# A change to a kernel

A Trainium2 kernel in raw Bass. Each change is traced through the code before it is run; then its result is given, and at the end why.

## The inputs

From the reference program:

~~~python
kernel_name = 'mk_recurrent_d1_jaxref_r4_18acc3'
_drawn_inputs = setup_inputs
def setup_inputs(seed: int=0):
    np.random.seed(seed)
    _w = jnp.asarray
    def _L0_attn_setup():
        import jax, jax.numpy as jnp
        import numpy as np
        B, T, V, D = (4, 512, 512, 128)
        key = jax.random.key(seed)
        ks = jax.random.split(key, 8)
        x = jax.random.normal(ks[0], (B, T, V), dtype=jnp.float32)
        Wq = 0.02 * jax.random.normal(ks[1], (V, D), dtype=jnp.float32)
        Wk = 0.02 * jax.random.normal(ks[2], (3, V, D), dtype=jnp.float32)
        Wv = 0.02 * jax.random.normal(ks[3], (3, V, D), dtype=jnp.float32)
        Wo = 0.02 * jax.random.normal(ks[4], (D, V), dtype=jnp.float32)
        Wg = 0.02 * jax.random.normal(ks[5], (V, 3), dtype=jnp.float32)
        decay_logits = jnp.array([0.0, 3.0, 5.0], dtype=jnp.float32)
        out_scale = jnp.float32(0.1)
        return {'x': x, 'Wq': Wq, 'Wk': Wk, 'Wv': Wv, 'Wo': Wo, 'Wg': Wg, 'decay_logits': decay_logits, 'out_scale': out_scale}
    _L0_attn_in = _L0_attn_setup()
    def _L0_ffn_setup():
        import jax, jax.numpy as jnp
        import numpy as np
        HIDDEN = 512
        INTER = 1376
        LUT_SIZE = 16
        def _ghost_linear(x, idx, lut):
            w = lut[idx]
            return jnp.einsum('bsh,oh->bso', x, w)
        key = jax.random.key(seed)
        k_x, k_lut, k_g, k_u, k_d = jax.random.split(key, 5)
        x = jax.random.normal(k_x, (2, 1024, HIDDEN), dtype=jnp.float32)
        lut = jax.random.normal(k_lut, (LUT_SIZE,), dtype=jnp.float32) * 0.02
        gate_idx = jax.random.randint(k_g, (INTER, HIDDEN), 0, LUT_SIZE, dtype=jnp.int32)
        up_idx = jax.random.randint(k_u, (INTER, HIDDEN), 0, LUT_SIZE, dtype=jnp.int32)
        down_idx = jax.random.randint(k_d, (HIDDEN, INTER), 0, LUT_SIZE, dtype=jnp.int32)
        return {'x': x, 'lut': lut, 'gate_idx': gate_idx, 'up_idx': up_idx, 'down_idx': down_idx}
    _L0_ffn_in = _L0_ffn_setup()
    _d = {'L0_attn_x': _L0_attn_in['x'], 'L0_attn_Wq': _L0_attn_in['Wq'], 'L0_attn_Wk': _L0_attn_in['Wk'], 'L0_attn_Wv': _L0_attn_in['Wv'], 'L0_attn_Wo': _L0_attn_in['Wo'], 'L0_attn_Wg': _L0_attn_in['Wg'], 'L0_attn_decay_logits': _L0_attn_in['decay_logits'], 'L0_attn_out_scale': _L0_attn_in['out_scale'], 'L0_ffn_lut': _L0_ffn_in['lut'], 'L0_ffn_gate_idx': _L0_ffn_in['gate_idx'], 'L0_ffn_up_idx': _L0_ffn_in['up_idx'], 'L0_ffn_down_idx': _L0_ffn_in['down_idx']}
    _x0 = _d['L0_attn_x']
    _d['L0_attn_x'] = jax.random.normal(jax.random.fold_in(jax.random.key(seed), 1), (8, 1024, 512), dtype=_x0.dtype)
    del _x0
    return _d
def setup_inputs(seed=0):
    import zlib
    import numpy as np
    out = dict(_drawn_inputs(seed))
    spreads = {}
    factors = {}
    for name, (base, spread) in spreads.items():
        noise = np.random.default_rng([zlib.crc32(name.encode()), seed]).standard_normal(out[name].shape)
        drawn = base * np.exp(spread * noise) if base else spread * noise
        out[name] = jnp.asarray(drawn.astype(out[name].dtype))
    for name, factor in factors.items():
        out[name] = (out[name] * factor).astype(out[name].dtype)
    return out
~~~

## The kernel

This version passes the check below. Parts that the changes do not touch are left out, as marked.

~~~python
from contextlib import ExitStack
import concourse.bass as bass
from concourse import mybir
ALU = mybir.AluOpType
ACT = mybir.ActivationFunctionType
AX = mybir.AxisListType
F32 = mybir.dt.float32
F16 = mybir.dt.float16
I32 = mybir.dt.int32
P = 128
BANK = 512
GT = 4
GRP = GT * P
# ... lines 14 to 20 left out
QP = -14
SP = -16
HP = -(7 + 2 * WP + XP)
def attention_ffn_kernel(nc, x, idx, lut, wq, wk, wv, wo, wg, decay_logits, out_scale, out):
    NTOK, V = x.shape
    D = wq.shape[1]
    NH = wk.shape[0]
    KC = V // P
    F = 1376
    FC = -(-F // P)
    FM = [min(P, F - m * P) for m in range(FC)]
    T = 1024
# ... lines 33 to 38 left out
    HALF = GRP // 2
    HV = V // 2
    NSET = -(-FC // 2)
    NP = 7
    NPG = NSET * NP
    MS = [[m for m in (2 * s, 2 * s + 1) if m < FC] for s in range(NSET)]
    MW = [P * len(ms) for ms in MS]
# ... lines 46 to 55 stand in the diff
    NSLOT = -(-ND // 2)
    NSEQ = NPG + NE * NSLOT
    RING = 2 * NP
    assert FC == 2 * ND + 1 and GPB * NSEQ % RING == 0
# ... lines 60 to 69 stand in the diff
    NDIR = 5
    UNITS = [("down", b) for b in range(whole, whole + NDIR)]
    SETS = [5, 2, 3, 4, 1, 0]
# ... lines 73 to 81 left out
    NU = len(UNITS)
# ... lines 83 to 104 left out
    PIECES, MIDDLE = {}, {}
# ... lines 106 to 120 left out
    for k, (bank, chain, other) in CHAIN.items():
# ... lines 122 to 131 left out
    LATE = 3
    ORDERED = [piece for u in range(NU + LATE) for piece in MIDDLE.get(u, []) + PIECES.get(u, [])]
# ... lines 134 to 141 left out
    before = {}
    for n, (s, op, part) in enumerate(ORDERED):
        BUSY[s, op, part] = before.get(bank_of(s, op), 0)
        before[bank_of(s, op)] = n + 1
# ... lines 146 to 175 left out
    with ExitStack() as ctx:
        def sb(name, shape, dt):
            return ctx.enter_context(nc.sbuf_tensor(name, shape, dt))
        def ps(name, dt=F32):
            return ctx.enter_context(nc.psum_tensor(name, [P, BANK], dt))
# ... lines 181 to 188 stand in the diff
        x_next = sb("x_next", [P, GT, V], F32)
        x_out = sb("x_out", [P, GT, V], F32)
        xp = sb("xp", [P, 2, V], F32)
        xhat_half = sb("xhat_half", [P, GT, 2, V], F16)
        xt = sb("xt", [P, 2, 2 * KC, GRP], F16)
# ... lines 194 to 196 left out
        chalf = sb("chalf", [P, 2, 2, 4 * HV], F16)
# ... lines 198 to 224 left out
        fade_v = sb("fade_v", [P, NH], F32)
        nhalf = sb("nhalf", [P, GT], F32)
        WO, LUT = 4, 5
# ... lines 228 to 245 left out
        logit = sb("logit", [P, GT, NH], F32)
# ... lines 247 to 263 left out
        eye4 = mask[:, 0].rearrange("p (q c) -> p q c", q=CG)
        HB = 2 * ND * NE * HALF * 2
# ... lines 266 to 277 stand in the diff
            return at[k].bitcast(F16).rearrange("p (s j c) -> p s j c", s=2, **dims)
        h = at["h"].bitcast(F16).rearrange("p (a s e t) -> p a s e t", a=2, s=ND, e=NE)
        qk_hi, qk_lo = (halves("qk", j=1 + NH)[:, s] for s in range(2))
        v_hi, v_lo = (halves("v", j=GT)[:, s] for s in range(2))
        vb_hi, vb_lo = (halves("vb", j=GT)[:, s] for s in range(2))
        ht = at["vb"].bitcast(F16)[:, HD:HD + 2 * GRP].rearrange("p (a t) -> p a t", a=2)
        cb = at["cb"].rearrange("p (b m t) -> p b m t", b=6, m=2)
        XC, YC, ZC, SC = (cb[:, 0], cb[:, 1]), cb[:, 2], cb[:, 3], (cb[:, 4], cb[:, 5])
        C11, P5, C12, C22, C21 = cb[:, 0], cb[:, 2], cb[:, 3], cb[:, 4], cb[:, 1]
# ... lines 287 to 310 stand in the diff
                 xhat_half[:, :, :, :].rearrange("p t a (b c) -> p (t a) b c", b=2)]
        a21 = tt[:, 0:2].rearrange("p c v -> p (c v)").bitcast(F16).rearrange("p (s c) -> p s c", s=2)
        n_ix = CG * BANK // 2
        spare = x_out[:, :, :].rearrange("p t v -> p (t v)")
        codes = [spare[:, n:n + n_ix].bitcast(F16).rearrange("p (q c) -> p q c", q=CG) for n in (0, n_ix)]
        for half in (xt[:, 1].rearrange("p k t -> p (k t)"), chalf[:, :, :, :].rearrange("p a s v -> p (a s v)")):
            codes += [half[:, n:n + CG * BANK].rearrange("p (q c) -> p q c", q=CG) for n in (0, CG * BANK)]
# ... lines 318 to 324 stand in the diff
        s_xn = sem("next_x_in")
        s_xo = sem("x_to_add_in")
# ... lines 327 to 343 left out
        s_scale = sem("scales_ready")
# ... lines 345 to 349 left out
        s_ahi = sem("a_hi_ready")
        s_alo = sem("a_lo_ready")
# ... lines 352 to 355 left out
        s_sum = sem("sum_stored")
        s_wr = [[sem(f"block_written{par}_{p}") for p in range(NP)] for par in range(2)]
        s_dwr = [sem(f"down_blocks_written{k}") for k in range(ND)]
# ... lines 359 to 364 left out
        s_xhi = sem("xhat_hi_ready")
        s_xlo = sem("xhat_lo_ready")
        s_xt = [sem(f"xt_in{t}") for t in range(GT)]
# ... lines 368 to 373 left out
        s_qkl = sem("qk_lo_ready")
        s_pv = sem("v_in_psum")
        s_v = sem("v_hi_ready")
        s_vl = sem("v_lo_ready")
        s_lg = sem("logits_ready")
        s_vb = sem("vb_ready")
        s_vbh = sem("vb_hi_ready")
        s_vbl = sem("vb_lo_ready")
# ... lines 382 to 385 left out
        s_pr = sem("probs_ready")
# ... lines 387 to 389 left out
        s_mix = sem("gated_ready")
# ... lines 391 to 393 left out
        s_st = sem("state_ready")
        s_bl = [sem(f"blend_in{t}") for t in range(GT)]
        s_go = sem("transposes_let_go")
        s_pp = sem("product_in_psum")
        s_e1 = sem("first_copied")
        s_u2 = sem("u2_ready")
        s_u4 = sem("u4_ready")
        s_c22 = sem("c22_ready")
        s_c12 = sem("c12_ready")
        s_c21 = sem("c21_ready")
        s_sg1 = sem("silu1_ready")
# ... lines 405 to 417 left out
        s_ca = sem("down_block_added")
        s_z = sem("attn_ready")
        s_pso = sem("attn_in_psum")
        s_g = sem("g_ready")
        s_y1 = sem("product_ready")
        s_yr = sem("y_ready")
        x_v = x.rearrange("(n t p) v -> n p t v", t=GT, p=P)
        out_v = out.rearrange("(n t p) v -> n p t v", t=GT, p=P)
        f_up = scale_up[:, :].bitcast(F32)
        f_down = scale_down[:, :].bitcast(F32)
# ... lines 428 to 433 left out
        UPDATE = {9: 0, 18: 1, 30: 2}
        ROWS1 = {16: 0, 27: 1}
# ... lines 436 to 442 stand in the diff
        NMIX = 2 * NH
        NRS = 8
        NTT = 4
        NHS = 4
        MATS = [0, 1, 2, 3, WO]
        SQUARE_AT = {17: 0, 18: 1, 19: 2, 20: 3, 21: WO}
        HIGH_AT = {25: 0, 26: 1, 27: 2, 28: 3, 29: WO}
        LOW_AT = {29: 0, 30: 1, 31: 2, 32: 3, 33: WO}
        SCALES_AT = 26
# ... lines 452 to 466 stand in the diff
            return i * GPB + (GPB - 1 - g)
        def width(s):
# ... lines 469 to 482 left out
        block = ctx.enter_context(nc.Block())
        @block.sync
        def _(sp):
# ... lines 486 to 510 left out
            def transpose(dst, src, done):
                sp.sem_inc(s_go, 1)
                sp.dma_start_transpose(dst, src).then_inc(done, 16)
# ... lines 514 to 520 stand in the diff
                    sp.wait_ge(s_cast_down[u[1] - whole - NDIR], 16)
                elif u[0] == "ends":
# ... lines 523 to 627 left out
        def _(pool):
# ... lines 629 to 694 left out
            def heads(ap):
                return ap.rearrange("p (h c) -> p h c", h=NH)
            def group(i, g, last, ahead):
                gi = i * GPB + g
                def low1(s):
                    pool.wait_ge(s_hh1, gi * NSET + s + 1)
                    if s == ND:
                        M = FM[FC - 1]
# ... lines 703 to 706 left out
                def low2(s):
                    pool.wait_ge(s_hh2, gi * NSET + s + 1)
                    if s == ND:
                        M = FM[FC - 1]
# ... lines 711 to 718 left out
                def h_sums2(s):
                    c0 = (gi * ND + s) * NHS
# ... lines 721 to 730 left out
                def fade(n):
# ... lines 732 to 734 left out
                    pool.wait_ge(s_st, gi * GT + n + 1)
                    G_.tensor_tensor(heads(faded[:, :]), heads(state[:, :]),
                                     fade_tile[:, :].unsqueeze(2).broadcast_to([P, NH, P]), ALU.mult).then_inc(s_fade, 1)
                def finish(n):
                    block, t0, v0 = ((C11, 2, 0), (C12, 2, HV), (C22, 0, HV), (C21, 0, 0))[n]
                    to = x_out[:, t0:t0 + 2, v0:v0 + HV]
                    if n == 0:
                        pool.wait_ge(s_xo, 16 * GT * (gi + 1))
# ... lines 743 to 749 stand in the diff
                def x_sums(pair):
                    c0 = (gi * 2 + 2 + pair) * NTT
                    b11, b21 = xp[:, 0, 0:HV], xp[:, 0, HV:V]
                    b12, b22 = xp[:, 1, 0:HV], xp[:, 1, HV:V]
                    pool.wait_ge(s_xh, gi * GT + GT + 2 * pair + 2)
                    G_.tensor_tensor(tt[:, T1], b12, b11, ALU.subtract).then_inc(s_tt, 1)
                    G_.tensor_tensor(tt[:, T3], b22, b12, ALU.subtract).then_inc(s_tt, 1)
                    pool.wait_ge(s_tt, c0 + 1)
# ... lines 758 to 804 left out
        def _(act):
            act.sem_inc(s_g, FREE)
            act.sem_inc(s_z, FREE)
            def copy(dst, src, **kw):
# ... lines 809 to 817 stand in the diff
                if n == WO:
# ... lines 819 to 831 left out
            def store(b):
# ... lines 833 to 840 left out
                else:
# ... lines 842 to 844 left out
                    for n, op in enumerate(ops):
                        if op == A21:
                            if s != SETS[0]:
                                prev = SETS[SETS.index(s) - 1]
# ... lines 849 to 852 left out
            def store_sum(s, op, part):
                act.wait_ge(s_psum, NTH[s, op, part] + 1)
                bank = B[bank_of(s, op)]
# ... lines 856 to 867 left out
                elif s not in SETS:
                    copy(held(s, op, part), bank[:, 0:HV]).then_inc(s_sum, 1)
                else:
                    if part == 0 and EARLY[s]:
                        act.wait_ge(s_wr[s % 2][op], 16 * EARLY[s])
                    copy(held(s, op, part), bank[:, 0:width(s)]).then_inc(s_sum, 1)
            for b in range(NU + LATE):
                for piece in MIDDLE.get(b, ()):
                    store_sum(*piece)
# ... lines 877 to 883 stand in the diff
                    square(SQUARE_AT[b])
                if b in HIGH_AT:
# ... lines 886 to 891 stand in the diff
                gi = i * GPB + g
                if g == 0:
                    copy(warm[:, :], dlog[:, 0:1])
                def x_sums_high(pair):
                    act.wait_ge(s_tt, (gi * 2 + 3 + pair) * NTT)
# ... lines 897 to 902 stand in the diff
                    act.wait_ge(s_pp, made(gi, s, 0))
                    if s == QK:
                        if gi:
# ... lines 906 to 915 stand in the diff
                def qk_high(n):
                    done = ((s_c22, of_set(gi, QK) + 1), (s_pp, made(gi, QK, 4)), (s_c12, of_set(gi, QK) + 1),
                            (s_c21, of_set(gi, QK) + 1))[n]
                    block, j0, t0 = QKB[n]
                    act.wait_ge(*done)
                    if n == 0:
                        act.wait_ge(s_y1, gi * GT + GT)
                    if j0 == 0:
                        copy(q32[:, t0:t0 + HALF], block[:, 0], scale=2.0 ** QP).then_inc(s_q32, 1)
                    copy(qk_hi[:, j0:j0 + 2, t0:t0 + HALF], block, scale=2.0 ** QP).then_inc(s_qk, 1)
# ... lines 926 to 947 stand in the diff
                    q, (M, w) = gi * NSET + s, shape(s)
                    act.wait_ge(s_c12, of_set(gi, s) + 1)
                    nc.scalar.activation(YB[s][0:M, 0:w], YB[s][0:M, 0:w], ACT.Silu,
                                         scale=f_down[0:M, LUT:LUT + 1]).then_inc(s_sg2, 1)
                def high1(s):
                    act.wait_ge(s_h1, gi * NSET + s + 1)
                    if s == ND:
                        M = FM[FC - 1]
# ... lines 956 to 958 left out
                def high2(s):
                    act.wait_ge(s_h2, gi * NSET + s + 1)
                    if s == ND:
                        M = FM[FC - 1]
# ... lines 963 to 996 left out
                def partial(n):
                    to, bank, e = ((C11, 1, E11), (P5, 2, ET1), (C12, 1, EN2), (C22, 1, ET3))[n]
# ... lines 999 to 1005 left out
                def silu_out(n):
                    if n == GT - 1:
                        act.wait_ge(s_pf, gi * 4 + 4)
                        act.wait_ge(s_hl1, gi * NSET + NSET + 2 * FREE)
                        src, dst = FB[1][:, :], C21.rearrange("p m t -> p (m t)")
                    else:
                        act.wait_ge(s_ca, gi * GT + (1, 3, 4)[n] + FREE)
                        src = dst = (C11, C12, C22)[n]
# ... lines 1014 to 1023 stand in the diff
                    x_sums_high(1)
# ... lines 1025 to 1038 left out
        def _(dve):
# ... lines 1040 to 1045 left out
            def step(ins):
                init[0] += 1
                ins.then_inc(s_init, 1)
                dve.wait_ge(s_init, init[0])
# ... lines 1050 to 1091 left out
            def low_part(n, order):
                dve.wait_ge(s_ahi, order + 1)
                if n == WO:
                    src, dst, hi = wo32[:, :], wo_lo[:, :], wo_hi[:, :]
                else:
                    cut = slice(*PARTS[n])
# ... lines 1098 to 1103 stand in the diff
                ins = V_.tensor_scalar(code[:, j:j + 1], pquad[:, :], float(CG * j), None, ALU.add)
                ins.then_inc(s_init, 1)
# ... lines 1106 to 1137 left out
            for b in range(NU + 1):
# ... lines 1139 to 1165 left out
                if b == SCALES_AT:
                    dve.wait_ge(s_sum, NTH["squares", 0, 0] + 1)
                    exponents(gsum[:, :], slice(0, LUT), 40.0, 200.0)
                    shifted(scale_up[:, 0:LUT], up_e[:, 0:LUT], s_scale)
                    down_exponents(slice(0, LUT), FP)
# ... lines 1171 to 1189 stand in the diff
                V_.tensor_scalar(oscale[:, :], oscale[:, :], f_down[:, n:n + 1], 2.0 ** OP[m], ALU.mult,
                                 ALU.mult).then_inc(s_osc, 1)
                dve.wait_ge(s_osc, m + 1)
            dve.wait_ge(s_pow, 3)
            V_.tensor_scalar(fade_q[:, :], fade_t[:, :], 2.0 ** SP, None, ALU.mult).then_inc(s_osc, 1)
            V_.tensor_scalar(fade_v[:, :], fade_s[:, :], 2.0 ** QP, None, ALU.mult).then_inc(s_osc, 1)
            dve.wait_ge(s_osc, 6)
            def heads(ap):
                return ap.rearrange("p (h c) -> p h c", h=NH)
            def spread(col):
                return col[:, :].unsqueeze(2).broadcast_to([P, NH, P])
# ... lines 1201 to 1207 stand in the diff
            def softmax_out(gi):
                n0 = gi * NSM
                dve.wait_ge(s_exp, gi + 1)
                V_.tensor_reduce(lsum[:, :], lexp[:, :, :], AX.X, ALU.add).then_inc(s_sm, 1)
                dve.wait_ge(s_sm, n0 + 3)
                V_.reciprocal(lrs[:, :], lsum[:, :]).then_inc(s_sm, 1)
                dve.wait_ge(s_sm, n0 + 4)
# ... lines 1215 to 1218 left out
            def mix(gi, g, n):
                t = DOWN[n]
                c0 = (gi * GT + n + 1) * NMIX
# ... lines 1222 to 1275 left out
            def update_state(i, g, n):
                if n == GT - 1 and g == GPB - 1:
                    dve.wait_ge(s_pat, (i * GPB + g) * GT + n + 1)
                    V_.memset(state[:, :], 0.0).then_inc(s_st, 1)
# ... lines 1280 to 1283 left out
                V_.tensor_tensor(state[:, :], B[0][:, 0:HD], faded[:, :], ALU.add).then_inc(s_st, 1)
            def group(i, g, last, ahead):
# ... lines 1286 to 1291 stand in the diff
                    xc = XB[s][0:M, 0:w]
                    dve.wait_ge(s_e1, of_set(gi, s) + 1)
                    dve.wait_ge(s_pp, made(gi, s, 1))
                    V_.tensor_tensor(xc, xc, pair(1, s), ALU.subtract).then_inc(s_u2, 1)
                def u4(s):
                    q, (M, w) = gi * NSET + s, shape(s)
                    dve.wait_ge(s_u2, of_set(gi, s) + 1)
                    if s == 0:
                        dve.wait_ge(s_yr, gi * GT + FREE)
                    elif 0 < s < ND:
                        dve.wait_ge(s_h2, q)
                    dve.wait_ge(s_pp, made(gi, s, 2))
                    V_.tensor_tensor(YB[s][0:M, 0:w], pair(3, s), XB[s][0:M, 0:w], ALU.add).then_inc(s_u4, 1)
                def c22(s):
                    q, (M, w) = gi * NSET + s, shape(s)
                    dve.wait_ge(s_u4, of_set(gi, s) + 1)
                    dve.wait_ge(s_pp, made(gi, s, 3))
                    if s == QK and gi:
                        dve.wait_ge(s_yr, gi * GT - GT + 2 + FREE)
                    if s == ND:
                        dve.wait_ge(s_hl2, q - 1 + 2 * FREE)
                    V_.tensor_tensor(ZB[s][0:M, 0:w], pair(2, s), YB[s][0:M, 0:w], ALU.add).then_inc(s_c22, 1)
                def c12(s):
                    q, (M, w) = gi * NSET + s, shape(s)
                    dve.wait_ge(s_c22, of_set(gi, s) + 1)
                    dve.wait_ge(s_pp, made(gi, s, 5))
                    V_.tensor_tensor(YB[s][0:M, 0:w], YB[s][0:M, 0:w], pair(3, s), ALU.subtract).then_inc(s_c12, 1)
                def c21(s):
                    q, (M, w) = gi * NSET + s, shape(s)
                    xc = XB[s][0:M, 0:w]
                    dve.wait_ge(s_pp, made(gi, s, 6))
                    V_.tensor_tensor(xc, pair(2, s), xc, ALU.add).then_inc(s_c21, 1)
                def qk_low(n):
                    block, j0, t0 = QKB[n]
# ... lines 1326 to 1341 left out
                c12(QK)
                qk_low(1)
# ... lines 1344 to 1359 stand in the diff
                    xc = XC[s % 2][0:M, 0:w]
                    dve.wait_ge(s_c21, of_set(gi, s) + 1)
                    dve.wait_ge(s_sg1, q + 1)
                    V_.scalar_tensor_tensor(out=xc, in0=SC[s % 2][0:M, 0:w], scalar=f_hf[0:M, 0:1], in1=xc, op0=ALU.mult,
                                            op1=ALU.mult).then_inc(s_h1, 1)
# ... lines 1365 to 1468 left out
        def _(pe):
# ... lines 1470 to 1555 left out
            def three(bank, pairs, cols, M=P):
                n = 0
                for k, (sh, sl, mh, ml) in enumerate(pairs):
                    for a, b in ((sh, mh), (sh, ml), (sl, mh)):
                        ins = T_.matmul(bank[0:M, 0:cols], a, b, start=(n == 0), stop=(n == 3 * len(pairs) - 1))
                        n += 1
                return ins
            def sum3(out, ah, al, bh, bl):
                T_.matmul(out, ah, bh, start=True, stop=False)
                T_.matmul(out, ah, bl, start=False, stop=False)
                return T_.matmul(out, al, bh, start=False, stop=True)
            def scores(gi, g, n):
# ... lines 1568 to 1575 stand in the diff
                    ins = sum3(B[1][:, h * D:(h + 1) * D], qk_hi[:, 1 + h, cols], qk_lo[:, 1 + h, cols],
                               qk_hi[:, 0, cols], qk_lo[:, 0, cols])
                ins.then_inc(s_psc, 1)
            def retrieve(i, g, n):
                gi = i * GPB + g
                t = DOWN[n]
                cols = slice(t * P, (t + 1) * P)
# ... lines 1583 to 1601 left out
            def product(i, g, s, p):
                gi = i * GPB + g
                xh, xl = xt_hi[:, g], xt_lo[:, g]
                prev = of_set(gi, s)
                fresh = True
# ... lines 1607 to 1626 stand in the diff
                elif p == 5:
                    bank, k0, cols = FB[3], 2, hi
                    pe.wait_ge(s_u4, prev + 1)
# ... lines 1630 to 1642 stand in the diff
                    kb, c0 = QBASE[p]
# ... lines 1644 to 1656 stand in the diff
                ins.then_inc(s_pp, 1)
            def queries_keys(i, g):
                gi = i * GPB + g
                for t in range(GT):
                    pe.wait_ge(s_xt[t], 16 * (gi + FREE))
                for p in range(NP):
                    product(i, g, QK, p)
# ... lines 1664 to 1680 stand in the diff
                        scores(gi, g, SCORES[n])
                    if n in RETRIEVE:
                        retrieve(i, g, RETRIEVE[n])
                def chunk(bank, row, v, fresh):
                    M = FM[FC - 1]
                    pe.wait_ge((s_hl2, s_hl1)[row], gi * NSET + NSET + 2 * FREE)
                    for j in range(2):
                        cols = slice((1 - row) * HALF + j * P, (1 - row) * HALF + (j + 1) * P)
# ... lines 1689 to 1695 left out
                def down(e, bank, fresh=True, more=False):
                    low, c = ((s_hl2, gi * NSET + 2 * FREE) if e < ET1 else
                              (s_hl1, gi * NSET + 2 * FREE) if e == EN4 else (s_hsl, gi * ND + FREE))
                    for k in range(NSLOT):
                        n = NPG + e * NSLOT + k
                        slot = ring_slot(g, n)
# ... lines 1702 to 1756 left out
def kernel(**inputs):
# ... lines 1758 to 1761 left out
    B, T, V = a["attn_x"].shape
    F = a["ffn_gate_idx"].shape[0]
# ... lines 1764 to 1766 left out
    parts = [w.T.reshape(V // 128, 128, F).transpose(1, 0, 2).reshape(128, -1)
             for w in (a["ffn_gate_idx"], a["ffn_up_idx"])]
    parts.append(down.reshape(chunks, 128, V).transpose(1, 0, 2).reshape(128, -1))
    cols = sum(p.shape[1] for p in parts)
# ... lines 1771 to 1788 left out
~~~

## The check

Each version is built for the chip and then run in the instruction-level simulator with its race detector on. The run must end, and the outputs must be finite and agree with the reference within bounds. A version can fail by a data race, a semaphore race, a deadlock, NaN or inf, wrong values, a read of memory that it has not written, or a refusal by the build. The simulator fills memory that was never written with NaN and refuses most reads of bytes that still belong to an earlier tile.

## Change 1, to the kernel above

~~~diff
--- before.py
+++ after.py
@@ -46,10 +46,14 @@
     A11, S2, S1, S3, A12, S4, A22 = range(NP)
     A21 = NP
     T1, T2, T3, T4 = range(4)
-    QK = -1
-    SPG = NSET + 1
+    QK, VG = -2, -1
+    QKV = (1 + 2 * NH) * D + NH
+    CK, CV, CGT = D, (1 + NH) * D, (1 + 2 * NH) * D
+    SPG = NSET + 2
     QSUM = {S1: 0, S2: 1, S3: 2}
     QBASE = {A11: (0, 0), A12: (2, 0), A22: (2, 2 * P), S4: (0, 2 * P)}
+    VH = (NH * D + NH + 1) // 2
+    VBASE = {A11: (0, CV), A12: (2, CV), A22: (2, CV + VH), S4: (0, CV + VH)}
     ND = FC // 2
     E11, E21, ET1, EN2, E22, ET3, EN4, E12 = range(8)
     NE = 7
@@ -60,10 +64,7 @@
     OP = [-QP, -QP, -QP - SP, XP]
     W_DOWN = 2 * KC * F
     assert NBLK * BANK >= W_DOWN + FC * V
-    QKV = (1 + 2 * NH) * D + NH
-    CK, CV, CGT = D, (1 + NH) * D, (1 + 2 * NH) * D
     HD = NH * D
-    VB = [2, 3, 0, 1]
     TILES = [0, 2, 1, 3]
     DOWN = [3, 2, 1, 0]
     whole = W_DOWN // BANK + 1
@@ -181,8 +182,8 @@
         def sem(name):
             return ctx.enter_context(nc.semaphore(name))
         wd = sb("wd", [P, 2, V], F16)
-        a_hi = sb("a_hi", [P, KC, QKV], F16)
-        a_lo = sb("a_lo", [P, KC, QKV], F16)
+        a_hi = sb("a_hi", [P, KC, QKV + 1], F16)
+        a_lo = sb("a_lo", [P, KC, QKV + 1], F16)
         wo_hi = sb("wo_hi", [P, V], F16)
         wo_lo = sb("wo_lo", [P, V], F16)
         ring = sb("ring", [P, 2, NP, 2, BANK], F16)
@@ -266,12 +267,14 @@
         sizes = dict(cb=6 * BANK * 4, qk=(1 + NH) * GRP * 4, v=GT * HD * 4, vb=GT * HD * 4,
                      kn=GT * HD * 4, ph=HD * 4, bl=GRP * 4, h=HB)
         build = UNR * CG * CG * BANK * 2
-        region = sb("region", [P, max(sum(sizes.values()), build + KC * QKV * 4 + 16 * BANK * 2) // 4], F32)
+        region = sb("region", [P, max(sum(sizes.values()), build + KC * (QKV + 1) * 4 + 16 * BANK * 2) // 4], F32)
         at = {}
         pos = 0
         for k, n in sizes.items():
             at[k] = region[:, pos // 4:(pos + n) // 4]
             pos += n
+        B = [ps("B0"), ps("B1"), ps("B2"), ps("B3")]
+        vbank = [v[:, :] for v in B]
         fb = ctx.enter_context(nc.psum_tensor("F", [P, 4, BANK], F32))
         FB = [fb[:, n] for n in range(4)]
         def halves(k, **dims):
@@ -287,24 +290,36 @@
         XB = {n: XC[max(n, 0) % 2] for n in range(QK, NSET)}
         YB = {n: YC if n < ND else XC[ND % 2][:, 1:2] for n in range(QK, NSET)}
         ZB = {n: ZC if n < ND else SC[ND % 2][:, 1:2] for n in range(QK, NSET)}
+        XB[VG], YB[VG], ZB[VG] = (v[:, :, 0:VH] for v in (XC[1], SC[0], SC[1]))
         QKB = ((ZC, 2, HALF), (FB[0].rearrange("p (m t) -> p m t", m=2), 0, 0), (YC, 0, HALF), (XC[0], 2, 0))
         attn = at["qk"].rearrange("p (t v) -> p t v", t=GT)
         blend_t = at["bl"].bitcast(F16).rearrange("p (b s t) -> p b s t", b=GT, s=2)
         k_nat = at["kn"].bitcast(F16).rearrange("p (s j d) -> p s j d", s=2, d=D)
         probs = faded
         pr_half = at["ph"].bitcast(F16).rearrange("p (s t) -> p s t", s=2)
-        vb32 = at["bl"][:, 0:HD]
+        vb32 = at["bl"][:, 0:2 * VH].rearrange("p (t c) -> p t c", t=2)
         n_oh = UNR * CG * CG * BANK // 2
         onehot = region[:, 0:n_oh].bitcast(F16).rearrange("p (u j q c) -> p u j q c", u=UNR, j=CG, q=CG)
-        a32 = region[:, n_oh:n_oh + KC * QKV].rearrange("p (k c) -> p k c", k=KC)
+        a32 = region[:, n_oh:n_oh + KC * (QKV + 1)].rearrange("p (k c) -> p k c", k=KC)
         wo32 = q32
         qs32 = [xp[:, n] for n in range(2)] + [hs[:, 2 * n:2 * n + 2].rearrange("p a t -> p (a t)") for n in range(2)]
         sums = [v.rearrange("p (k c) -> p k c", k=2) for v in qs32]
+        vs32 = chalf[:, :, :, :].rearrange("p a s v -> p (a s v)").bitcast(F32)
+        sums += [vs32[:, 2 * VH * n:2 * VH * (n + 1)].rearrange("p (k c) -> p k c", k=2) for n in range(4)]
+        vsum = [xhat_half[:, 2 + n].rearrange("p s v -> p (s v)") for n in range(2)]
+        vsum.append(region[:, sum(sizes.values()) // 4:sum(sizes.values()) // 4 + 2 * VH].bitcast(F16))
         def qs_half(n, lo):
+            if n % 4 == 3:
+                c = 2 * P if n == 3 else CV + VH
+                return (a_hi, a_lo)[lo][:, 0:2, c:c + (2 * P if n == 3 else VH)]
             if n < 3:
                 return qsum[:, n, lo].rearrange("p (k c) -> p k c", k=2)
-            return (a_hi, a_lo)[lo][:, 0:2, 2 * P:4 * P]
-        staged = region[:, n_oh + KC * QKV:n_oh + KC * QKV + 4 * BANK * 2].bitcast(F16).rearrange(
+            return vsum[n - 4][:, 2 * VH * lo:2 * VH * (lo + 1)].rearrange("p (k c) -> p k c", k=2)
+        VGB = ((ZB[VG], 1, 2), (vbank[0].rearrange("p (m t) -> p m t", m=2)[:, :, 0:VH], 0, 0), (YB[VG], 0, 2),
+               (XB[VG], 1, 0))
+        PIECE = (((0, 0, D), (1, D, VH)), ((1, 0, 2 * D - VH), (2, 2 * D - VH, HD - VH)))
+        WIDE = (VH, HD - VH)
+        staged = region[:, n_oh + KC * (QKV + 1):n_oh + KC * (QKV + 1) + 4 * BANK * 2].bitcast(F16).rearrange(
             "p (k e a c) -> p k e a c", k=2, e=8, a=2)
         stage = [xtc[:, :, :].rearrange("p (e a) c -> p e a c", a=2),
                  xt[:, 0].rearrange("p e (a c) -> p e a c", a=2), staged[:, 0], staged[:, 1],
@@ -318,7 +333,6 @@
         assert len(codes) == SLOTS
         def landed(b):
             return 16 * (b // SLOTS + (b % SLOTS >= NDIR))
-        B = [ps("B0"), ps("B1"), ps("B2"), ps("B3")]
         LUHI = [FB[0], FB[2]]
         LULO = [FB[1], FB[3]]
         LU = [fb[:, 0:2], fb[:, 2:4]]
@@ -436,7 +450,6 @@
         ROWS2 = {17: 0, 27: 1}
         BLEND = {20: 0, 30: 1}
         EXP, GATES = 0, 4
-        XSUMHI = {0: 0}
         XPOSE = {4: 0, 6: 1}
         PARTS = ((0, CK), (CK, CV), (CV, CGT), (CGT, QKV))
         NSM = 6
@@ -452,15 +465,15 @@
         NORM_AT = 8
         XHAT_AT = {13: 0, 14: 1, 16: 2, 17: 3}
         XLOW_AT = {14: 0, 15: 1, 17: 2, 18: 3}
-        QSUM_AT = {NU: (0, 1), NU + 1: (2, 3)}
+        QSUM_AT = {NU: (0, 1), NU + 1: (2, 3), NU + 2: (4, 5, 6, 7)}
         X_AT = 7
         X2_AT, NORM2_AT = 26, 30
         WEIGHTS_AT = {12: 0, 13: 1, 14: 2, 15: 3}
         FREE = 1
         def shape(s):
-            return (P, 2) if s == QK else (FM[MS[s][0]], len(MS[s]))
+            return (P, 2) if s < 0 else (FM[MS[s][0]], len(MS[s]))
         def of_set(gi, s):
-            return gi * SPG + s + 1
+            return gi * SPG + s + 2
         def made(gi, s, p):
             return of_set(gi, s) * NP + p + 1
         def row_group(i, g):
@@ -514,7 +527,7 @@
             def transpose_x(par, j, n):
                 t = TILES[j]
                 sp.wait_ge(s_xlo, n)
-                transpose(xt[:, par, :, t * P:(t + 1) * P], xhat_half[:, t].rearrange("p s v -> p (s v)"), s_xt[t])
+                transpose(xt[:, par, :, t * P:(t + 1) * P], xhat_half[:, j % 2].rearrange("p s v -> p (s v)"), s_xt[t])
             def load_codes(b):
                 u = UNITS[b]
                 if u[0] == "down":
@@ -743,7 +756,7 @@
                     pool.wait_ge(s_y1, gi * GT + n + 1 + GT)
                     G_.tensor_tensor(to, to, block, ALU.add).then_inc(s_yr, 1)
                 def x_low(j):
-                    t = TILES[j]
+                    t = j % 2
                     pool.wait_ge(s_xhi, gi * GT + GT + j + 1)
                     G_.tensor_tensor(xhat_half[:, t, 1], xp[:, j % 2], xhat_half[:, t, 0],
                                      ALU.subtract).then_inc(s_xlo, 1)
@@ -809,9 +822,9 @@
                 return nc.scalar.activation(dst, src, ACT.Copy, **kw)
             act.wait_ge(s_par, 32)
             nc.scalar.activation(decay[:, :], dlog[:, :], ACT.Exp, scale=-1.0).then_inc(s_dec, 1)
-            def x_high(j, n):
+            def x_high(j, n, slot):
                 act.wait_ge(s_xh, n)
-                copy(xhat_half[:, TILES[j], 0], xp[:, j % 2]).then_inc(s_xhi, 1)
+                copy(xhat_half[:, slot, 0], xp[:, j % 2]).then_inc(s_xhi, 1)
             def square(n):
                 if n == 0:
                     act.wait_ge(s_w, 16 * (2 + 2 * NH))
@@ -877,7 +890,7 @@
                 if b < NU:
                     store(b)
                 if b in XHAT_AT:
-                    x_high(XHAT_AT[b], XHAT_AT[b] + 1)
+                    x_high(XHAT_AT[b], XHAT_AT[b] + 1, TILES[XHAT_AT[b]])
                 for piece in PIECES.get(b, ()):
                     store_sum(*piece)
                 if b in SQUARE_AT:
@@ -886,6 +899,9 @@
                     high(HIGH_AT[b])
                 if b in QSUM_AT:
                     for n in QSUM_AT[b]:
+                        if n == 4:
+                            act.wait_ge(s_dwr[ND - 1], 16)
+                            act.wait_ge(s_dwr[3], 16)
                         act.wait_ge(s_scale, 2 + n + 1)
                         copy(qs_half(n, 0), sums[n]).then_inc(s_ahi, 1)
             def group(i, g, last, ahead):
@@ -897,6 +913,8 @@
                     copy(chalf[:, pair, 0], tt[:, :, :].rearrange("p c v -> p (c v)")).then_inc(s_th, 1)
                 def pair(bank, s):
                     M, w = shape(s)
+                    if s == VG:
+                        return vbank[bank].rearrange("p (m t) -> p m t", m=2)[:, :, 0:VH]
                     return FB[bank][:, :].rearrange("p (m t) -> p m t", m=2)[0:M, 0:w]
                 def first_copy(s):
                     q, (M, w) = gi * NSET + s, shape(s)
@@ -906,10 +924,10 @@
                             act.wait_ge(s_yr, gi * GT - GT + 1 + FREE)
                         act.wait_ge(s_dwr[2], 16)
                         act.wait_ge(s_dwr[3], 16)
+                    elif s == VG:
+                        act.wait_ge(s_yr, gi * GT + FREE)
                     else:
                         act.wait_ge(s_hl1, q - 1 + 2 * FREE)
-                    if s == 0:
-                        act.wait_ge(s_yr, gi * GT + FREE)
                     if s >= 2:
                         act.wait_ge(s_hs, (gi * ND + s - 1) * NHS)
                     copy(XB[s][0:M, 0:w], pair(0, s)).then_inc(s_e1, 1)
@@ -926,22 +944,37 @@
                 first_copy(QK)
                 if not last:
                     act.wait_ge(s_dwr[ND - 1], 16)
-                    x_high(0, gi * GT + GT + 1)
-                    x_high(1, gi * GT + GT + 2)
+                    x_high(0, gi * GT + GT + 1, 0)
+                    x_high(1, gi * GT + GT + 2, 1)
                 for n in range(4):
                     qk_high(n)
-                for t in range(GT):
-                    act.wait_ge(s_pv, gi * GT + t + 1)
-                    copy(v_hi[:, t], B[VB[t]][:, 0:HD], scale=2.0 ** QP).then_inc(s_v, 1)
-                    copy(logit[:, t], B[VB[t]][:, HD:HD + NH], scale=f_down[:, 3:4]).then_inc(s_lg, 1)
-                    act.wait_ge(s_vb, gi * GT + t + 1)
-                    copy(vb_hi[:, t], vb32[:, :]).then_inc(s_vbh, 1)
-                    if t in XSUMHI and not last:
-                        x_sums_high(XSUMHI[t])
+                def v_high(n):
+                    done = ((s_c22, of_set(gi, VG) + 1), (s_pp, made(gi, VG, 4)), (s_c12, of_set(gi, VG) + 1),
+                            (s_c21, of_set(gi, VG) + 1))[n]
+                    block, half, t0 = VGB[n]
+                    w, c0 = WIDE[half], half * VH
+                    act.wait_ge(*done)
+                    copy(v_hi[:, t0:t0 + 2, c0:c0 + w], block[:, :, 0:w], scale=2.0 ** QP).then_inc(s_v, 1)
+                    if half:
+                        copy(logit[:, t0:t0 + 2], block[:, :, w:w + NH], scale=f_down[:, 3:4]).then_inc(s_lg, 1)
+                def vb_high(n):
+                    block, half, t0 = VGB[n]
+                    w, c0 = WIDE[half], half * VH
+                    act.wait_ge(s_vb, (gi * 4 + n + 1) * 2)
+                    copy(vb_hi[:, t0:t0 + 2, c0:c0 + w], vb32[:, :, 0:w]).then_inc(s_vbh, 1)
+                first_copy(VG)
+                if not last:
+                    x_sums_high(0)
+                for n in range(4):
+                    v_high(n)
+                    vb_high(n)
                 def silu1(s):
                     q, (M, w) = gi * NSET + s, shape(s)
                     act.wait_ge(s_pp, made(gi, s, 4))
                     act.wait_ge(s_hl2, q - 1 + 2 * FREE)
+                    if s == 0:
+                        act.wait_ge(s_vl, gi * 4 + 4)
+                        act.wait_ge(s_vb, (gi * 4 + 4) * 2)
                     nc.scalar.activation(SC[s % 2][0:M, 0:w], pair(0, s), ACT.Silu,
                                          scale=f_down[0:M, LUT:LUT + 1]).then_inc(s_sg1, 1)
                 def silu2(s):
@@ -1014,10 +1047,12 @@
                     nc.scalar.activation(dst, src, ACT.Silu, scale=f_hf[:, 1:2]).then_inc(s_g, 1)
                 partial(0)
                 if not last:
-                    x_high(2, gi * GT + GT + 3)
+                    act.wait_ge(s_xt[TILES[0]], 16 * (gi + 1 + FREE))
+                    x_high(2, gi * GT + GT + 3, 0)
                 silu_out(0)
                 if not last:
-                    x_high(3, gi * GT + GT + 4)
+                    act.wait_ge(s_xt[TILES[1]], 16 * (gi + 1 + FREE))
+                    x_high(3, gi * GT + GT + 4, 1)
                 partial(1)
                 attn_out(0)
                 if not last:
@@ -1098,6 +1133,8 @@
                     src, dst, hi = a32[:, :, cut], a_lo[:, :, cut], a_hi[:, :, cut]
                 V_.scalar_tensor_tensor(out=dst, in0=src, scalar=f_up[:, n:n + 1], in1=hi, op0=ALU.mult,
                                         op1=ALU.subtract).then_inc(s_alo, 1)
+            for m in (a32, a_hi, a_lo):
+                step(V_.memset(m[:, :, QKV:QKV + 1], 0.0))
             dve.wait_ge(s_const, 1)
             step(V_.tensor_scalar(pquad[:, :], pidx[:, :], CG - 1, None, ALU.bitwise_and))
             for j in range(CG):
@@ -1171,19 +1208,25 @@
                     shifted(scale_down[:, 0:LUT], down_e[:, 0:LUT], s_scale)
                 if b in LOW_AT:
                     low_part(LOW_AT[b], MATS.index(LOW_AT[b]))
+            def weight_sums(parts, c1, c2, w, n0):
+                for n, cut in parts:
+                    step(V_.tensor_scalar(a32[:, :, cut], a32[:, :, cut], f_up[:, n:n + 1], None, ALU.mult))
+                b11, b12, b21, b22 = (a32[:, k:k + 2, c:c + w] for c in (c1, c2) for k in (0, 2))
+                for n, (a, b, op) in enumerate(((b21, b22, ALU.add), (sums[n0], b11, ALU.subtract),
+                                                (b11, b21, ALU.subtract), (sums[n0 + 1], b12, ALU.subtract)), n0):
+                    if n % 2:
+                        dve.wait_ge(s_scale, 2 + n)
+                    V_.tensor_tensor(sums[n], a, b, op).then_inc(s_scale, 1)
+            def sums_low(n0):
+                for n in range(n0, n0 + 4):
+                    dve.wait_ge(s_ahi, len(MATS) + n + 1)
+                    V_.tensor_tensor(qs_half(n, 1), sums[n], qs_half(n, 0), ALU.subtract).then_inc(s_alo, 1)
             dve.wait_ge(s_ahi, len(MATS))
             dve.wait_ge(s_alo, len(MATS))
-            for n, cut in ((0, slice(0, CK)), (1, slice(CK, CV))):
-                step(V_.tensor_scalar(a32[:, :, cut], a32[:, :, cut], f_up[:, n:n + 1], None, ALU.mult))
-            b11, b12, b21, b22 = (a32[:, k:k + 2, c:c + 2 * P] for c in (0, 2 * P) for k in (0, 2))
-            for n, (a, b, op) in enumerate(((b21, b22, ALU.add), (sums[0], b11, ALU.subtract),
-                                            (b11, b21, ALU.subtract), (sums[1], b12, ALU.subtract))):
-                if n in (1, 3):
-                    dve.wait_ge(s_scale, 2 + n)
-                V_.tensor_tensor(sums[n], a, b, op).then_inc(s_scale, 1)
-            for n in range(4):
-                dve.wait_ge(s_ahi, len(MATS) + n + 1)
-                V_.tensor_tensor(qs_half(n, 1), sums[n], qs_half(n, 0), ALU.subtract).then_inc(s_alo, 1)
+            weight_sums(((0, slice(0, CK)), (1, slice(CK, CV))), 0, 2 * P, 2 * P, 0)
+            sums_low(0)
+            weight_sums(((2, slice(CV, CGT)), (3, slice(CGT, QKV))), CV, CV + VH, VH, 4)
+            sums_low(4)
             dve.wait_ge(s_lscale, 3)
             dve.wait_ge(s_par, 32)
             for m, n in enumerate((0, 1, 2, WO)):
@@ -1201,7 +1244,7 @@
             wide = lambda ap: ap[:, :].unsqueeze(2).broadcast_to([P, GT, NH])
             def softmax_in(gi):
                 n0 = gi * NSM
-                dve.wait_ge(s_lg, gi * GT + GT)
+                dve.wait_ge(s_lg, gi * 2 + 2)
                 V_.tensor_reduce(lmax[:, :], logit[:, :, :], AX.X, ALU.max).then_inc(s_sm, 1)
                 dve.wait_ge(s_sm, n0 + 1)
                 V_.tensor_tensor(lsub[:, :, :], logit[:, :, :], wide(lmax), ALU.subtract).then_inc(s_sm, 1)
@@ -1286,6 +1329,8 @@
                 gi = i * GPB + g
                 def pair(bank, s):
                     M, w = shape(s)
+                    if s == VG:
+                        return vbank[bank].rearrange("p (m t) -> p m t", m=2)[:, :, 0:VH]
                     return FB[bank][:, :].rearrange("p (m t) -> p m t", m=2)[0:M, 0:w]
                 def u2(s):
                     q, (M, w) = gi * NSET + s, shape(s)
@@ -1344,16 +1389,33 @@
                 c21(QK)
                 qk_low(2)
                 qk_low(3)
-                for t in range(GT):
-                    dve.wait_ge(s_lg, gi * GT + t + 1)
-                    if t:
-                        dve.wait_ge(s_vbl, gi * GT + t)
-                    V_.tensor_tensor(heads(vb32[:, :]), heads(B[VB[t]][:, 0:HD]), spread(fade_v),
-                                     ALU.mult).then_inc(s_vb, 1)
-                    V_.scalar_tensor_tensor(out=v_lo[:, t], in0=B[VB[t]][:, 0:HD], scalar=2.0 ** QP, in1=v_hi[:, t],
-                                            op0=ALU.mult, op1=ALU.subtract).then_inc(s_vl, 1)
-                    dve.wait_ge(s_vbh, gi * GT + t + 1)
-                    V_.tensor_tensor(vb_lo[:, t], vb32[:, :], vb_hi[:, t], ALU.subtract).then_inc(s_vbl, 1)
+                def v_low(n):
+                    block, half, t0 = VGB[n]
+                    w, c0 = WIDE[half], half * VH
+                    done = ((s_c22, of_set(gi, VG) + 1), (s_pp, made(gi, VG, 4)), (s_c12, of_set(gi, VG) + 1),
+                            (s_c21, of_set(gi, VG) + 1))[n]
+                    dve.wait_ge(*done)
+                    if n:
+                        dve.wait_ge(s_vbl, gi * 4 + n)
+                    for hd, a, b in PIECE[half]:
+                        V_.tensor_scalar(vb32[:, :, a:b], block[:, :, a:b], fade_v[:, hd:hd + 1], None,
+                                         ALU.mult).then_inc(s_vb, 1)
+                    dve.wait_ge(s_v, gi * 4 + n + 1)
+                    V_.scalar_tensor_tensor(out=v_lo[:, t0:t0 + 2, c0:c0 + w], in0=block[:, :, 0:w], scalar=2.0 ** QP,
+                                            in1=v_hi[:, t0:t0 + 2, c0:c0 + w], op0=ALU.mult,
+                                            op1=ALU.subtract).then_inc(s_vl, 1)
+                    dve.wait_ge(s_vbh, gi * 4 + n + 1)
+                    V_.tensor_tensor(vb_lo[:, t0:t0 + 2, c0:c0 + w], vb32[:, :, 0:w], vb_hi[:, t0:t0 + 2, c0:c0 + w],
+                                     ALU.subtract).then_inc(s_vbl, 1)
+                u2(VG)
+                u4(VG)
+                c22(VG)
+                v_low(0)
+                c12(VG)
+                v_low(1)
+                c21(VG)
+                v_low(2)
+                v_low(3)
                 softmax_in(gi)
                 def h1(s):
                     q, (M, w) = gi * NSET + s, shape(s)
@@ -1568,8 +1630,9 @@
                 t = DOWN[n]
                 cols = slice(t * P, (t + 1) * P)
                 if n == 0:
-                    for done in (s_lg, s_vl, s_vbl, s_qkl):
-                        pe.wait_ge(done, gi * GT + GT)
+                    pe.wait_ge(s_lg, gi * 2 + 2)
+                    for done in (s_vl, s_vbl, s_qkl):
+                        pe.wait_ge(done, gi * 4 + 4)
                 else:
                     pe.wait_ge(s_pr, gi * GT + n)
                 for h in range(NH):
@@ -1607,20 +1670,27 @@
                 lo, hi = slice(0, HALF), slice(HALF, GRP)
                 if p == 0:
                     bank, k0, cols = FB[0], 0, lo
-                    pe.wait_ge(*((s_z, gi * GT + FREE) if s == QK else (s_qkl, gi * 4 + 2) if s == 0 else
-                                 (s_sg1, gi * NSET + s)))
+                    pe.wait_ge(*((s_z, gi * GT + FREE) if s == QK else (s_st, gi * GT + 1) if s == VG else
+                                 (s_qkl, gi * 4 + 2) if s == 0 else (s_sg1, gi * NSET + s)))
+                    if s == VG:
+                        pe.wait_ge(s_sum, len(ORDERED))
                 elif p == 1:
                     bank, c = FB[1], T2
-                    pe.wait_ge(*((s_g, gi * GT + FREE) if s == QK else (s_u2, prev)))
+                    if s == VG:
+                        pe.wait_ge(s_alo, len(MATS) + 8)
+                        if gi:
+                            pe.wait_ge(s_pr, gi * GT)
+                    else:
+                        pe.wait_ge(*((s_g, gi * GT + FREE) if s == QK else (s_u2, prev)))
                     if s == QK:
                         pe.wait_ge(s_xtc, 32 * (gi + FREE))
                         pe.wait_ge(s_alo, len(MATS) + 4)
                 elif p == 2:
                     bank, c = FB[3], T1
-                    pe.wait_ge(*((s_ca, gi * GT + FREE) if s == QK else (s_c12, prev)))
+                    pe.wait_ge(*((s_ca, gi * GT + FREE) if s == QK else (s_mix, (gi * GT + 1) * NMIX) if s == VG else (s_c12, prev)))
                 elif p == 3:
                     bank, c = FB[2], T3
-                    pe.wait_ge(*((s_ca, gi * GT + FREE) if s == QK else (s_c21, prev)))
+                    pe.wait_ge(*((s_ca, gi * GT + FREE) if s == QK else (s_mix, (gi * GT + 1) * NMIX) if s == VG else (s_c21, prev)))
                 elif p == 4:
                     bank, k0, cols, fresh = FB[0], 2, lo, False
                     pe.wait_ge(s_e1, prev + 1)
@@ -1630,13 +1700,20 @@
                 else:
                     bank, c, fresh = FB[2], T4, False
                     pe.wait_ge(s_c22, prev + 1)
-                if s != QK:
+                if s == VG:
+                    bank = vbank[FB.index(bank)]
+                if s >= 0:
                     slot = ring_slot(g, s * NP + p)
                     pe.wait_ge(s_ring[slot // NP][slot % NP], ring_in(i, g, s * NP + p))
                 def weights(n, k):
-                    if s != QK:
+                    if s >= 0:
                         w, M = MW[s], FM[MS[s][n]]
                         return [ring[:, slot // NP, slot % NP, hl, k * w + n * P:k * w + n * P + M] for hl in range(2)]
+                    if s == VG:
+                        if p in QSUM:
+                            return [qs_half(4 + QSUM[p], lo)[:, k] for lo in range(2)]
+                        kb, c0 = VBASE[p]
+                        return [a[:, kb + k, c0:c0 + VH] for a in (a_hi, a_lo)]
                     if p in QSUM:
                         at0 = k * 2 * P + n * P
                         return [qsum[:, QSUM[p], hl, at0:at0 + P] for hl in range(2)]
@@ -1644,13 +1721,16 @@
                     return [a[:, kb + k, c0 + n * P:c0 + n * P + P] for a in (a_hi, a_lo)]
                 M, ways = shape(s)
                 for n in range(ways):
-                    out_ = bank[0:M, n * HALF:(n + 1) * HALF]
+                    out_ = bank[0:M, n * HALF:n * HALF + (VH if s == VG else HALF)]
                     for k in range(2):
                         sh, sl = weights(n, k)
                         if p in (0, 4, 5):
                             mh, ml = xh[:, k0 + k, cols], xl[:, k0 + k, cols]
                         else:
                             mh, ml = xtc[:, 2 * c + k], xtc[:, 8 + 2 * c + k]
+                        if s == VG:
+                            toks = slice(n * P, (n + 1) * P)
+                            sh, sl, mh, ml = mh[:, toks], ml[:, toks], sh, sl
                         for a, b in ((sh, mh), (sh, ml), (sl, mh)):
                             ins = T_.matmul(out_, a, b, start=fresh, stop=False, skip_group_check=True)
                             fresh = False
@@ -1664,17 +1744,8 @@
             def group(i, g):
                 gi = i * GPB + g
                 xh, xl = xt_hi[:, g], xt_lo[:, g]
-                for t in range(GT):
-                    cols = slice(t * P, (t + 1) * P)
-                    if t == 0:
-                        pe.wait_ge(s_mix, (gi * GT + 1) * NMIX)
-                        pe.wait_ge(s_sum, len(ORDERED))
-                    elif t == 2:
-                        pe.wait_ge(s_st, gi * GT + 1)
-                    elif t == 3 and gi:
-                        pe.wait_ge(s_pr, gi * GT)
-                    three(B[VB[t]], [(xh[:, k, cols], xl[:, k, cols], a_hi[:, k, CV:QKV], a_lo[:, k, CV:QKV])
-                                         for k in range(KC)], HD + NH).then_inc(s_pv, 1)
+                for p in range(NP):
+                    product(i, g, VG, p)
                 for n in range(NPG):
                     product(i, g, n // NP, n % NP)
                     if n in SCORES:
~~~

### Trace

1. Hunks in order.
- Constants: QK=-2, VG=-1, SPG=8, QKV=899, VH=(384+3+1)//2=194, VBASE; VB is removed.
- `a_hi`/`a_lo` and `a32` widen to 900 columns; B is allocated before fb, and `vbank` aliases it.
- Views: XB/YB/ZB[VG] on cb1, cb4, cb5; `vb32` [P,2,194] in bl; `sums[4..7]` in `chalf`; `vsum` in `xhat_half` slots 2, 3 and region; VGB, PIECE, WIDE.
- QSUM_AT gains NU+2; `of_set` becomes gi*8+s+2.
- `transpose_x`, `x_low` and the grouped `x_high` use two xhat slots; setup `x_high` keeps TILES slots.
- ACT: dwr waits, `first_copy(VG)`, `v_high`, `vb_high`, waits in `silu1(0)`, s_xt waits.
- DVE: pad memsets, `weight_sums`, `sums_low`, `v_low`, s_lg at 2 per group.
- PE: `scores` waits, VG in `product`, seven VG products instead of four `three` calls.

2. Shapes. CV=512 and CV+VH=706, so the second half ends at 900, the widened width. Column 899 is never loaded; who writes it? `step(V_.memset(m[:, :, QKV:QKV+1], 0.0))` covers all three tensors, and the moved `staged` starts behind the wider a32. Half 0 holds v columns 0..193. Half 1 holds 190 v columns, three logits and one pad. PIECE gives head 1 local 128..193, then 0..61, and head 2 62..189: 384 columns exactly.

3. Algebra. `weight_sums` runs the old four formulas with c1=512, c2=706. S4 (n=7, n%4==3) goes to `a_hi[:, 0:2, 706:900]`, where VBASE[S4]=(0, 706) reads it; A21 is overwritten but no VG product uses it. QKB's blocks, as (weight half, token half), are Z(1,1), bank0(0,0), Y(0,1), X(1,0); VGB says Z(1,t0=2), bank0(0,0), Y(0,2), X(1,0). Swapping operands transposes only each block, so the values agree.

4. Setup counts. s_scale holds 2 before the sums. n=4 makes it 7, and n=5 waits for 2+5=7; n=7 waits for 9 after n=6. ACT waits 2+n+1 for n=4..7. LATE=3 makes the loop reach NU+2, so ACT posts s_ahi 5+8 and DVE posts s_alo 13. PE asks `len(MATS) + 8`=13 before the first VG sum. No cycle: DVE finishes `sums_low(0)` on QSUM_AT NU and NU+1, then feeds NU+2.

5. Where do the sums live? `xhat_half` is the last stage, so `s_dwr[ND - 1]` covers slots 2 and 3. The sizes add to 78336 bytes. vsum[2] starts there and takes 1552 bytes; if it falls in the staged area, the wait on `s_dwr[3]` covers staged[:, 1]. chalf has 2048 floats and 1552 are used. Its earlier users include the last codes; the ACT setup loop, as printed, writes no group-0 `chalf`, but other setup lines are left out.

6. xhat slots. For gi=0, `x_high(2, ..., 0)` reuses slot 0 after `s_xt[TILES[0]]` reaches 32, the group-1 transpose of j=0. `x_low(2)` is ordered through s_xhi. Slots 2 and 3 stay for vsum. Setup writes slots 0,2,1,3, while `transpose_x` now reads j%2. Would setup call it? If so, j=1 would read slot 1 too early. The setup SP lines are left out and no printed line calls it there.

7. PSUM release. Old banks: t=0→B2, 1→B3 (s_mix), 2→B0 (s_st), 3→B1 (s_pr). New: p0 B0 with `s_st`, p1 B1 with `s_pr`, p2 B3 and p3 B2 with `s_mix`. The s_sum wait moves to p0. All removed waits reappear on the right bank. In each bank the first matmul has start; the Trainium skill's PSUM page says this clears the whole bank's bits, so the second token tile at column 256 overwrites and p4 and p6 accumulate.

8. Handshake, gi=0. PE p0 → ACT `first_copy(VG)` → p4; DVE u2, u4, c22 release p5 and p6. Then v_low(0) writes vb32 (s_vb 1, 2); ACT v_high(0) gives s_v=1 and vb_high(0), waiting 2, gives s_vbh=1; DVE ends with s_vbl=1. `c12(VG)` and v_low(1) follow. For n=3, s_vb is 8, s_v 4, s_vl 4, s_lg 2. For gi=1, `of_set(gi, QK)` is 8, matching eight sets per group. `scores` asks s_lg 2 and 4 of the others. No engine waits on a later item of its own.

9. Bank 0 at n=1: `v_high(1)` on ACT and the `tensor_scalar` of `v_low(1)` on DVE both wait only for s_pp(VG,4), and both read vbank[0]. Are these reads ordered? No: vb_high(0) orders ACT before DVE's vb_lo(0), but v_high(1) comes after it. The old code made DVE wait for s_lg first. The skill's PSUM page reports that two engines reading one bank × quadrant collide. In between, DVE runs a 388-wide subtraction and `c12(VG)`, while ACT starts v_high(1) directly after vb_high(0), so an overlap is possible but not the natural timing. Both are reads, so no bytes conflict.

10. SBUF reuse. cb1 held C21 and cb4 held C22; `first_copy(VG)` waits `s_yr, gi*GT+FREE`, and u4 and c22 follow it through s_e1. cb4 is next written by `silu1(0)`, which waits s_vl 4 and s_vb 8. cb1 is next written by first_copy(1), behind PE's `s_sg1, gi*NSET + s`, hence after silu1(0). XC[0] in first_copy(0) follows v_high on ACT, whose s_c22(VG) comes after qk_low(3) on DVE. The s_yr wait removed at s=0 is passed earlier by VG on the same queue.

11. Operands. Stationary is 128 tokens and moving 194 columns, within a bank; fp16 sums feed both matmul inputs. `fade_v[:, hd:hd+1]` is a legal per-partition scalar, and every v_low instruction has at most one PSUM tensor input.

12. Weighing. Counts, bank releases and the algebra close. What remains is the unordered read pair on bank 0 (riskiest, only reads, spaced by vb_lo and c12) and the unseen setup users of `transpose_x` and `chalf`. The riskiest new writes, into cb1/cb4/cb5, are closed by `act.wait_ge(s_yr, gi * GT + FREE)` and the s_vl wait in silu1. The forecast is a pass, with a race as the main alternative.

Verdict before the run: it passes the check (chance of passing: 60 in 100).

### Result

The version failed with a data race.

~~~text
PsumBankConflict: PSUM bank conflict (core 0): DVE READ(B0) and the earlier Activation READ(B0) both use PSUM bank 0, partitions 0-31, and nothing orders them: the earlier instruction is Activation instruction #191 and engine DVE is only synchronized with Activation instructions through #190.
Prior Instruction I-5832 : ACT Activation wait:S[product_in_psum]>=12 out=[dt.float16@region_set+10240:[[39968, 128], [384, 2], [1, 194]]] in=[dt.float32@B0_set:[[512, 128], [256, 2], [1, 194]], 0, 0.00006103515625, 0] func=ActivationFunctionType.Copy  update:S[v_hi_ready]++1
Current Instruction I-9094 : DVE TensorScalarPtr wait:S[vb_lo_ready]>=1 out=[dt.float32@region_set+10112:[[19984, 128], [194, 2], [1, 128]]] in=[dt.float32@B0_set:[[512, 128], [256, 2], [1, 128]], dt.float32@fade_v_set:[[3, 128], [1, 1]]] op0=AluOpType.mult reverse0=False op1=AluOpType.bypass reverse1=False apply_transpose=False is_tensor_scalar_addr=False is_scalar_tensor_tensor=False is_tensor_tensor_scan=False negate_second_output=False  update:S[vb_ready]++1
~~~

## Trying a fix

Step 9 found it: Activation #191, I-5832, is `v_high(1)` reading B0 after product_in_psum 12; DVE I-9094, the `tensor_scalar` of `v_low(1)`, waits only for vb_lo_ready 1. The `s_v` wait must stand before that first B0 read, instead of between it and `v_lo`.

~~~diff
--- before.py
+++ after.py
@@ -1398,8 +1398,8 @@
                     if n:
                         dve.wait_ge(s_vbl, gi * 4 + n)
+                    dve.wait_ge(s_v, gi * 4 + n + 1)
                     for hd, a, b in PIECE[half]:
                         V_.tensor_scalar(vb32[:, :, a:b], block[:, :, a:b], fade_v[:, hd:hd + 1], None,
                                          ALU.mult).then_inc(s_vb, 1)
-                    dve.wait_ge(s_v, gi * 4 + n + 1)
                     V_.scalar_tensor_tensor(out=v_lo[:, t0:t0 + 2, c0:c0 + w], in0=block[:, :, 0:w], scalar=2.0 ** QP,
                                             in1=v_hi[:, t0:t0 + 2, c0:c0 + w], op0=ALU.mult,
~~~

`v_high(1)` raises `s_v` to 2 before `v_low(1)` touches B0, so the reads are ordered. No cycle arises: `v_high(n)` needs only block n and `vb_high(n - 1)`, whose `s_vb` count DVE has already posted. No count or space total changes. The remaining risk is a fault hidden behind this one, mainly in the two-slot xhat reuse against SP lines that are left out. Chance of passing: 77 in 100.

The patched version passed the check.

The run confirms that the moved `s_v` wait orders the B0 reads and that no fault hidden behind them fails the check; the patched version was not run on a chip. It cures the fault but over-orders: for n = 0, 2 and 3 the blocks lie in SBUF, so those multiplies lose their freedom to overlap `v_high(n)` for nothing. "waits only for vb_lo_ready 1" is false: `dve.wait_ge(*done)` stands before it. "needs only block n and `vb_high(n - 1)`" is too short for n = 0: `v_high(0)` also stands in the ACT queue behind `first_copy(VG)` and, unless the group is the last, `x_sums_high(0)`. There is still no new cycle, because `v_low(n)` already held the same `s_v` wait. Only its multiplies moved behind the wait, and ACT asks for their `s_vb` counts no earlier than `vb_high(n)`, which follows `v_high(n)`.

## Why change 1 failed

Two engines must not access one PSUM bank × quadrant at once, reads included. The rule comes from the message and the Trainium skill's PSUM page, which measured ScalarE reads against VectorE reads: on a chip an overlap of the two can raise `PSUM_COLLISION` and return wrong data. Before the change, `dve.wait_ge(s_lg, gi * GT + t + 1)` protected these lines, because it followed both ACT reads of the bank.

The trace in hindsight. Step 9 had the exact pair and answered "Are these reads ordered? No", then closed it with "possible but not the natural timing. Both are reads, so no bytes conflict." It assumed that likely timing and matching bytes matter. The PSUM page the step itself cites includes read against read, and the check looks for ordering, not for an overlap in one run.

Step 9 also miscounts: the subtraction in `v_low(0)` has half 1, so it covers 2·190 = 380 elements, not 388. Its "both wait only for s_pp(VG,4)" leaves out the wait of `v_low(1)` on `s_vbl`, which DVE itself raises after `vb_high(0)`, so it does not order `v_high(1)`. Step 12 carries the error of judgement on by ranking the pair as "only reads, spaced by vb_lo and c12". Its second doubt, unseen setup users of `transpose_x` and `chalf`, needed no repair: the patched version leaves those lines alone and passes.

To carry over. When a change replaces a wait on the other engine's finished read with a wait on the shared producer, check every PSUM bank that more than one engine accesses: two accesses by different engines to one bank × quadrant, two reads included, must be ordered through semaphores, directly or by a chain of waits, and spacing by other work is no order.
